# A change to a kernel

A Trainium2 kernel in raw Bass. Each change is traced through the code before it is run; then its result is given, and at the end why.

## The inputs

From the reference program:

~~~python
kernel_name = 'mk_conv_preact_d1_conv_nchw256_r4_664ca6'
_drawn_inputs = setup_inputs
def setup_inputs(seed: int=0):
    np.random.seed(seed)
    _w = jnp.asarray
    def _rec_inputs():
        import jax
        import jax.numpy as jnp
        _gk = jax.random.key(seed)
        x = -0.0003929 + 0.9999 * jax.random.normal(jax.random.fold_in(_gk, 1), (16, 64, 16, 16), jnp.float32)
        return x
    x = _rec_inputs()
    def _L0_conv_setup():
        import jax, jax.numpy as jnp
        import numpy as np
        HEADS = 8
        DIM_HEAD = 16
        DIM = 64
        HIDDEN = HEADS * DIM_HEAD
        EPS = 1e-05
        def group_norm(x, w, b, groups, eps=EPS):
            B, C, H, W = x.shape
            xg = x.reshape(B, groups, C // groups, H, W)
            mu = xg.mean(axis=(2, 3, 4), keepdims=True)
            var = xg.var(axis=(2, 3, 4), keepdims=True)
            xg = (xg - mu) * jax.lax.rsqrt(var + eps)
            x = xg.reshape(B, C, H, W)
            return x * w[None, :, None, None] + b[None, :, None, None]
        key = jax.random.key(seed)
        ks = jax.random.split(key, 4)
        B, H, W = (16, 16, 16)
        x = jax.random.normal(ks[0], (B, DIM, H, W), dtype=jnp.float32)
        qkv_w = jax.random.normal(ks[1], (3 * HIDDEN, DIM), dtype=jnp.float32) * 0.02
        qkv_b = jnp.zeros((3 * HIDDEN,), dtype=jnp.float32)
        out_w = jax.random.normal(ks[2], (DIM, HIDDEN), dtype=jnp.float32) * 0.02
        out_b = jnp.zeros((DIM,), dtype=jnp.float32)
        gn1_w = jnp.ones((DIM,), dtype=jnp.float32)
        gn1_b = jnp.zeros((DIM,), dtype=jnp.float32)
        gn2_w = jnp.ones((DIM,), dtype=jnp.float32)
        gn2_b = jnp.zeros((DIM,), dtype=jnp.float32)
        return {'x': x, 'gn1_w': gn1_w, 'gn1_b': gn1_b, 'qkv_w': qkv_w, 'qkv_b': qkv_b, 'out_w': out_w, 'out_b': out_b, 'gn2_w': gn2_w, 'gn2_b': gn2_b}
    _L0_conv_all = _L0_conv_setup()
    _L0_conv_in = {k: v for k, v in _L0_conv_all.items() if k in ('gn1_w', 'gn1_b', 'qkv_w', 'qkv_b', 'out_w', 'out_b', 'gn2_w', 'gn2_b')}
    del _L0_conv_all
    return {'x': x, 'L0_conv_gn1_w': _L0_conv_in['gn1_w'], 'L0_conv_gn1_b': _L0_conv_in['gn1_b'], 'L0_conv_qkv_w': _L0_conv_in['qkv_w'], 'L0_conv_qkv_b': _L0_conv_in['qkv_b'], 'L0_conv_out_w': _L0_conv_in['out_w'], 'L0_conv_out_b': _L0_conv_in['out_b'], 'L0_conv_gn2_w': _L0_conv_in['gn2_w'], 'L0_conv_gn2_b': _L0_conv_in['gn2_b']}
def setup_inputs(seed=0):
    import zlib
    import numpy as np
    out = dict(_drawn_inputs(seed))
    spreads = {'L0_conv_gn1_w': (1.0, 0.6),
     'L0_conv_gn1_b': (0.0, 0.507),
     'L0_conv_qkv_b': (0.0, 0.1),
     'L0_conv_out_b': (0.0, 0.1),
     'L0_conv_gn2_w': (1.0, 0.2),
     'L0_conv_gn2_b': (0.0, 0.1)}
    factors = {'L0_conv_qkv_w': 3.233}
    for name, (base, spread) in spreads.items():
        noise = np.random.default_rng([zlib.crc32(name.encode()), seed]).standard_normal(out[name].shape)
        drawn = base * np.exp(spread * noise) if base else spread * noise
        out[name] = jnp.asarray(drawn.astype(out[name].dtype))
    for name, factor in factors.items():
        out[name] = (out[name] * factor).astype(out[name].dtype)
    return out
~~~

## The kernel

This version passes the check below. Parts that the changes do not touch are left out, as marked.

~~~python
import numpy as np
import concourse.bass as bass
import concourse.mybir as mybir
# ... lines 4 to 10 stand in the diff
IMAGES, CHANNELS, SIDE = 16, 64, 16
PIX = SIDE * SIDE
HEADS, DIM = 8, 16
HIDDEN = HEADS * DIM
PAIRS = IMAGES // 2
P = 2 * CHANNELS
CHUNKS = PIX // 128
BLOCKS = 2 * CHUNKS
GROUPS = 32
GROUP_CH = CHANNELS // GROUPS
# ... lines 21 to 30 stand in the diff
            return ctx.enter_context(nc.sbuf_tensor(name, shape, dt))
# ... lines 32 to 49 stand in the diff
        dev2 = sb("dev2", [P, PAIRS])
        gvar = sb("gvar", [P, PAIRS])
        pow_in = sb("pow_in", [P, PAIRS, 2])
        rstd = sb("rstd", [P, PAIRS, 2])
        minus_half = sb("minus_half", [P, 2 * PAIRS])
        coef_a = sb("coef_a", [P, PAIRS])
        mean_a = sb("mean_a", [P, PAIRS])
        coef_b = sb("coef_b", [P, PAIRS])
        coef_p = sb("coef_p", [P, PAIRS])
        mean_r = sb("mean_r", [P, PAIRS])
        rest0 = sb("rest0", [P, PAIRS])
        xn = sb("xn", [P, 2, PIX])
        split = sb("split", [P, 2, 2, PIX], F32R)
        xt = sb("xt", [P, 2, 2, PIX], F32R)
        kmx = sb("kmx", [128, BLOCKS * HEADS])
        ek = sb("ek", [128, 2, BLOCKS * HIDDEN])
        tree = sb("tree", [128, BLOCKS * HEADS, 8])
        tree2 = sb("tree2", [128, BLOCKS * HEADS, 4])
        tree3 = sb("tree3", [128, BLOCKS * HEADS, 2])
        ks = sb("ks", [128, 2, BLOCKS * HEADS])
        rks = sb("rks", [128, BLOCKS * HEADS])
        vs = sb("vs", [128, 2, BLOCKS * HIDDEN])
        nqmax = sb("nqmax", [HIDDEN, 2, 2])
        eq = sb("eq", [HIDDEN, 2, 2, PIX])
        qs = sb("qs", [HIDDEN, 2, 2])
        rq = sb("rq", [HIDDEN, 2, 2])
        ctxm = sb("ctxm", [HIDDEN, 2, HIDDEN])
        fold = sb("fold", [HIDDEN, 2, 2, CHANNELS])
        ostat = sb("ostat", [P, 6])
        omv = sb("omv", [P, 2, 2])
        cdev = sb("cdev", [P, 2])
        msq = sb("msq", [P, 2])
        ve = sb("ve", [P, 2])
        orstd = sb("orstd", [P, 2])
        obc = sb("obc", [P, 1])
        tm = sb("tm", [P, 2])
        coef_q = sb("coef_q", [P, 2])
        coef_r = sb("coef_r", [P, 2])
        tt = sb("tt", [P, 2, PIX])
        res = sb("res", [P, 2, PIX])
        def bank(name, shape):
            return ctx.enter_context(nc.psum_tensor(name, shape, F32))
        kv_ps = [bank(f"kv_ps{u}", [128, BLOCKS, 2, HEADS, DIM]) for u in range(2)]
        q_ps = bank("q_ps", [128, 2, PIX])
        c_ps = bank("c_ps", [128, 512])
        o_ps = [bank(f"o_ps{u}", [128, 512]) for u in range(2)]
# ... lines 96 to 104 stand in the diff
        b_step = sem("b_step")
        b_ready = sem("b_ready")
        obc_done, obc_ready = sem("obc_done"), sem("obc_ready")
        xstat_ready, xmv_ready, gavg_done = sem("xstat_ready"), sem("xmv_ready"), sem("gavg_done")
# ... lines 109 to 114 stand in the diff
        tree_step = sem("tree_step")
        ksum_ready, rks_ready, vs_ready = sem("ksum_ready"), sem("rks_ready"), sem("vs_ready")
        qmax_ready, qexp_ready, rq_ready = sem("qmax_ready"), sem("qexp_ready"), sem("rq_ready")
        ctx_done, ctxm_ready, fold_done, fold_ready = (
            sem("ctx_done"), sem("ctxm_ready"), sem("fold_done"), sem("fold_ready"))
        out_done, ostat_ready, omv_ready = sem("out_done"), sem("ostat_ready"), sem("omv_ready")
        cen_done, cdev_ready, msq_ready = sem("cen_done"), sem("cdev_ready"), sem("msq_ready")
        var_done, ve_ready, gn2_step, gn2_ready = (
            sem("var_done"), sem("ve_ready"), sem("gn2_step"), sem("gn2_ready"))
        tm_ready = sem("tm_ready")
        tt_ready, res_ready = sem("tt_ready"), sem("res_ready")
# ... lines 126 to 131 stand in the diff
            if not isinstance(value, int) or value > 0:
                eng.wait_ge(semaphore, value)
        def run_pipeline(eng, step, first, steady, last):
            a, b = steady if LOOPS else (last + 1, last + 1)
            for i in range(first, a):
                step(i // 2, i % 2)
            if b > a:
                with eng.Fori(a // 2, b // 2) as j:
                    for i in (a, a + 1):
                        step(j + (i // 2 - a // 2), i % 2)
            for i in range(b, last + 1):
                step(i // 2, i % 2)
        def of(tensor, p):
            return tensor[:, bass.ds(p, 1)]
        block = ctx.enter_context(nc.Block())
        @block.sync
# ... lines 148 to 160 stand in the diff
                    return
# ... lines 162 to 172 stand in the diff
                    return
                wait(sp, res_ready, p + 1)
                sp.dma_start(o_pair[p], res[:, r, :]).then_inc(stored[r], DMA)
            def step(j, u):
                stack(j, u)
                store(j, u)
            run_pipeline(sp, step, -2, (4, 6), PAIRS + 3)
            for u in range(2):
# ... lines 181 to 189 stand in the diff
                    rstd[:, a:b, :], pow_in[:, a:b, :],
                    minus_half[:, 2 * a:2 * b].rearrange("p (a t) -> p a t", t=2),
                    ALU.pow).then_inc(rstd_ready, 1)
            def low_part(j, u):
                p, r, h = at(j, u, 2)
                if not there(p):
                    return
                wait(pool, hi_ready, p + 1)
                nc.gpsimd.tensor_tensor(split[:, r, 1, :], xn[:, r, :], split[:, r, 0, :].bitcast(F32),
                                        ALU.subtract).then_inc(lo_ready, 1)
            def key_sums(j, u):
                p, r, h = at(j, u, 0)
                if not there(p):
                    return
                wait(pool, kexp_ready, p + 1)
                wait(pool, tree_step, 3 * p)
                e = ek[:, r, :].rearrange("p (g d) -> p g d", d=DIM)
                nc.gpsimd.tensor_tensor(tree[:], e[:, :, 0:8], e[:, :, 8:16], ALU.add).then_inc(tree_step, 1)
                pool.wait_ge(tree_step, 3 * p + 1)
                nc.gpsimd.tensor_tensor(tree2[:], tree[:, :, 0:4], tree[:, :, 4:8],
# ... lines 210 to 217 left out
                                        ALU.add).then_inc(ksum_ready, 1)
            def gn2_coefficients(j, u):
                p, r, h = at(j, u, -4)
                if not there(p):
                    return
                wait(pool, ve_ready, p + 1)
                wait(pool, tm_ready, p + 1)
                wait(pool, tt_ready, p - 1)
                nc.gpsimd.tensor_tensor(orstd[:, r:r + 1], ve[:, r:r + 1], minus_half[:, 0:1],
                                        ALU.pow).then_inc(gn2_step, 1)
                pool.wait_ge(gn2_step, 2 * p + 1)
                nc.gpsimd.tensor_tensor(coef_q[:, r:r + 1], orstd[:, r:r + 1], par[:, GN2_W:GN2_W + 1],
                                        ALU.mult).then_inc(gn2_step, 1)
                pool.wait_ge(gn2_step, 2 * p + 2)
                nc.gpsimd.tensor_scalar(coef_r[:, r:r + 1], tm[:, r:r + 1], coef_q[:, r:r + 1],
                                        of(rest0, p), ALU.mult, ALU.add).then_inc(gn2_ready, 1)
            def step(j, u):
                gn2_coefficients(j, u)
                low_part(j, u)
# ... lines 237 to 256 stand in the diff
                nc.scalar.activation(w_hi[:], w_f[:], ACT.Copy).then_inc(w_step, 1)
            def affine(j, u):
                p, r, h = at(j, u, 2)
                if not there(p):
                    return
                wait(act, coef_ready, 1 if isinstance(p, int) and p < FIRST else 2)
                wait(act, lo_ready, p - 1)
                nc.scalar.activation(xn[:, r, :], x_sb[:, p, :], ACT.Identity, bias=of(coef_b, p),
                                     scale=of(coef_a, p)).then_inc(xn_ready, 1)
            def high_part(j, u):
                p, r, h = at(j, u, 2)
# ... lines 268 to 275 stand in the diff
                    return
                wait(act, ksub_ready, p + 1)
                nc.scalar.activation(ek[:, r, :], ek[:, r, :], ACT.Exp).then_inc(kexp_ready, 1)
            def query_exp(j, u):
                p, r, h = at(j, u, 0)
                if not there(p):
                    return
                wait(act, qmax_ready, p + 1)
                wait(act, out_done, p - 1)
                wait(act, rq_ready, p - 1)
                for image in range(2):
                    last = nc.scalar.activation(eq[:, r, image, :], q_ps[:, image, :], ACT.Exp,
                                                bias=nqmax[:, r, image:image + 1],
                                                accum_out=qs[:, r, image:image + 1])
                last.then_inc(qexp_ready, 1)
            def fold_copy(j, u):
                p, r, h = at(j, u, -2)
                if not there(p):
                    return
                wait(act, fold_done, p + 1)
                wait(act, rq_ready, p + 1)
                wait(act, out_done, p - 1)
                for image in range(2):
                    last = nc.scalar.activation(fold[:, r, image, :],
                                                fold_ps[:, image * CHANNELS:(image + 1) * CHANNELS],
                                                ACT.Copy, scale=rq[:, r, image:image + 1])
                last.then_inc(fold_ready, 1)
            def normalise(j, u):
                p, r, h = at(j, u, -4)
                if not there(p):
                    return
                wait(act, gn2_ready, p + 1)
                wait(act, res_ready, p - 1)
                nc.scalar.activation(tt[:, r, :], o_ps[r][:, 0:PIX], ACT.Identity,
                                     bias=coef_r[:, r:r + 1], scale=coef_q[:, r:r + 1]).then_inc(tt_ready, 1)
            def step(j, u):
                affine(j, u)
                high_part(j, u)
                normalise(j, u)
# ... lines 315 to 340 stand in the diff
                            ins = nc.tensor.matmul(kv_ps[r][:, image * CHUNKS + chunk, :, :, :], pixels,
                                                   w[:, HIDDEN:3 * HIDDEN], start=False,
                                                   stop=(chunk == CHUNKS - 1 and w is w_lo),
                                                   skip_group_check=True)
                ins.then_inc(kv_done, 1)
            def queries(j, u):
# ... lines 347 to 353 stand in the diff
                                 skip_group_check=True)
                for w in (w_hi, w_lo):
                    ins = nc.tensor.matmul(q_ps[:, :, :], w[:, 0:HIDDEN], xt[:, r, :, :], start=False,
                                           stop=(w is w_lo), skip_group_check=True)
                ins.then_inc(q_done, 1)
            def context(j, u):
                p, r, h = at(j, u, -1)
                if not there(p):
                    return
                wait(pe, vs_ready, p + 1)
                wait(pe, fold_ready, p)
                for blk in range(BLOCKS):
                    image, chunk = divmod(blk, CHUNKS)
                    cols = slice(blk * HIDDEN, (blk + 1) * HIDDEN)
                    ins = nc.tensor.matmul(ctx_ps[:, image * HIDDEN:(image + 1) * HIDDEN],
                                           vs[:, r, cols], ek[:, r, cols],
                                           start=(blk == 0), stop=(chunk == CHUNKS - 1), skip_group_check=True)
                ins.then_inc(ctx_done, 1)
            def folds(j, u):
                p, r, h = at(j, u, -2)
                if not there(p):
                    return
                wait(pe, ctxm_ready, p + 1)
                for image in range(2):
                    ins = nc.tensor.matmul(fold_ps[:, image * CHANNELS:(image + 1) * CHANNELS],
                                           ctxm[:, image, :], wo_sb[:], start=False, stop=True,
                                           skip_group_check=True)
                ins.then_inc(fold_done, 1)
            def outputs(j, u):
                p, r, h = at(j, u, -2)
                if not there(p):
                    return
                wait(pe, fold_ready, p + 1)
                wait(pe, tt_ready, p - 1)
                for image in range(2):
                    ins = nc.tensor.matmul(o_ps[r][image * CHANNELS:(image + 1) * CHANNELS, 0:PIX],
                                           fold[:, r, image, :], eq[:, r, image, :], start=True, stop=True)
                ins.then_inc(out_done, 1)
            def centre(j, u):
                p, r, h = at(j, u, -3)
                if not there(p):
                    return
                wait(pe, omv_ready, p + 1)
                nc.tensor.matmul(o_ps[r][:, MEAN:MEAN + 1], mats[:, CENTER, :], omv[:, r, 0:1],
                                 start=True, stop=True).then_inc(cen_done, 1)
            def variance(j, u):
                p, r, h = at(j, u, -3)
                if not there(p):
                    return
                wait(pe, msq_ready, p + 1)
                nc.tensor.matmul(o_ps[r][:, VAR:VAR + 1], mats[:, AVG_IMAGE, :], msq[:, r:r + 1],
# ... lines 405 to 441 stand in the diff
                dve.wait_ge(gavg_done, g + 1)
                nc.vector.tensor_tensor(dev[:, a:b], xmv[:, a:b, 0], avg[:, :, 0],
                                        ALU.subtract).then_inc(gn_step, 1)
                dve.wait_ge(gn_step, s + 1)
                nc.vector.tensor_tensor(dev2[:, a:b], dev[:, a:b], dev[:, a:b], ALU.mult).then_inc(gn_step, 1)
                dve.wait_ge(gn_step, s + 2)
                nc.vector.tensor_tensor(gvar[:, a:b], dev2[:, a:b], avg[:, :, 1], ALU.add).then_inc(gn_step, 1)
                dve.wait_ge(gn_step, s + 3)
# ... lines 450 to 455 stand in the diff
                                        ALU.mult).then_inc(gn_step, 1)
                nc.vector.tensor_scalar(coef_p[:, a:b], rstd[:, a:b, 0], 1.0, None, ALU.add)
                nc.vector.tensor_tensor(mean_r[:, a:b], rstd[:, a:b, 0], avg[:, :, 0],
                                        ALU.mult).then_inc(gn_step, 1)
                dve.wait_ge(gn_step, s + 5)
                nc.vector.tensor_tensor(mean_a[:, a:b], coef_a[:, a:b], avg[:, :, 0],
                                        ALU.mult).then_inc(gn_step, 1)
                nc.vector.tensor_scalar(rest0[:, a:b], mean_r[:, a:b], -1.0, par[:, GN2_B:GN2_B + 1],
                                        ALU.mult, ALU.add)
# ... lines 465 to 495 stand in the diff
                return kv_ps[r][:, :, 0, :, :]
            def values_of(r):
                return kv_ps[r][:, :, 1, :, :]
            def per_head(t):
                return t.rearrange("p (b g d) -> p b g d", b=BLOCKS, g=HEADS)
            def spread(t):
                return t.rearrange("p (b g) -> p b g", b=BLOCKS).unsqueeze(3).broadcast_to(
                    [128, BLOCKS, HEADS, DIM])
            def key_max(j, u):
                p, r, h = at(j, u, 0)
                if not there(p):
                    return
                wait(dve, kv_done, p + 1)
                wait(dve, ksub_ready, p)
                nc.vector.tensor_reduce(kmx[:], keys_of(r), AX.X, ALU.max).then_inc(kmax_ready, 1)
            def key_shift(j, u):
                p, r, h = at(j, u, 0)
                if not there(p):
                    return
                wait(dve, kmax_ready, p + 1)
                wait(dve, ctx_done, p - 1)
                nc.vector.tensor_tensor(per_head(ek[:, r, :]), keys_of(r), spread(kmx[:]),
                                        ALU.subtract).then_inc(ksub_ready, 1)
            def query_max(j, u):
                p, r, h = at(j, u, 0)
                if not there(p):
                    return
                wait(dve, q_done, p + 1)
                nc.vector.tensor_reduce(nqmax[:, r, :], q_ps[:, :, :], AX.X, ALU.max,
                                        negate=True).then_inc(qmax_ready, 1)
            def key_norm(j, u):
                p, r, h = at(j, u, -1)
# ... lines 528 to 531 left out
                nc.vector.reciprocal(rks[:], ks[:, r, :]).then_inc(rks_ready, 1)
            def scale_values(j, u):
                p, r, h = at(j, u, -1)
                if not there(p):
                    return
                wait(dve, rks_ready, p + 1)
                wait(dve, ctx_done, p - 1)
                nc.vector.tensor_tensor(per_head(vs[:, r, :]), values_of(r), spread(rks[:]),
                                        ALU.mult).then_inc(vs_ready, 1)
            def mask_context(j, u):
                p, r, h = at(j, u, -2)
                if not there(p):
                    return
                wait(dve, qexp_ready, p + 1)
                wait(dve, fold_ready, p - 1)
                nc.vector.reciprocal(rq[:, r, :], qs[:, r, :]).then_inc(rq_ready, 1)
                wait(dve, ctx_done, p + 1)
                wait(dve, fold_done, p)
                nc.vector.tensor_tensor(ctxm[:], ctx_ps.rearrange("p (i d) -> p i d", i=2),
# ... lines 551 to 570 stand in the diff
            def deviation(j, u):
# ... lines 572 to 577 stand in the diff
            def squared_deviation(j, u):
                p, r, h = at(j, u, -3)
                if not there(p):
                    return
                wait(dve, cdev_ready, p + 1)
                nc.vector.scalar_tensor_tensor(out=msq[:, r:r + 1], in0=cdev[:, r:r + 1],
                                               scalar=cdev[:, r:r + 1], in1=omv[:, r, 1:2],
                                               op0=ALU.mult, op1=ALU.add).then_inc(msq_ready, 1)
                nc.vector.tensor_tensor(tm[:, r:r + 1], cdev[:, r:r + 1], omv[:, r, 0:1],
                                        ALU.subtract).then_inc(tm_ready, 1)
            def variance_eps(j, u):
                p, r, h = at(j, u, -4)
                if not there(p):
                    return
                wait(dve, var_done, p + 1)
                nc.vector.tensor_scalar(ve[:, r:r + 1], o_ps[r][:, VAR:VAR + 1], EPS, None, ALU.add).then_inc(ve_ready, 1)
            def finish(j, u):
                p, r, h = at(j, u, -4)
                if not there(p):
                    return
                wait(dve, tt_ready, p + 1)
                wait(dve, stored[r], DMA * h)
                nc.vector.scalar_tensor_tensor(out=res[:, r, :], in0=x_sb[:, p, :], scalar=of(coef_p, p),
                                               in1=tt[:, r, :], op0=ALU.mult,
# ... lines 602 to 627 stand in the diff
    import concourse.bacc as bacc
    from concourse.bass_utils import run_bass_kernel_spmd
    arr = {k: np.ascontiguousarray(v) for k, v in inputs.items()}
    names = ("gn1_w", "gn1_b", "out_b", "gn2_w", "gn2_b")
    params = np.stack([np.concatenate([arr["L0_conv_" + n]] * 2) for n in names], axis=1)
    c = np.arange(P)
# ... lines 634 to 646 stand in the diff
    args = [nc.dram_tensor(n + "_dram", a.shape, mybir.dt.from_np(a.dtype), kind="ExternalInput").ap()
            for n, a in data.items()]
    out = nc.dram_tensor("out_dram", (IMAGES, CHANNELS, PIX), F32, kind="ExternalOutput").ap()
    attention_kernel(nc, *args, out)
    r = run_bass_kernel_spmd(nc, [{n + "_dram": a for n, a in data.items()}], core_ids=[0])
    return r.results[0]["out_dram"].reshape(IMAGES, CHANNELS, SIDE, SIDE)
~~~

## The check

Each version is built for the chip and then run in the instruction-level simulator with its race detector on. The run must end, and the outputs must be finite and agree with the reference within bounds. A version can fail by a data race, a semaphore race, a deadlock, NaN or inf, wrong values, a read of memory that it has not written, or a refusal by the build. The simulator fills memory that was never written with NaN and refuses most reads of bytes that still belong to an earlier tile.

## Change 1, to the kernel above

~~~diff
--- before.py
+++ after.py
@@ -4,7 +4,6 @@
 from contextlib import ExitStack
 F32 = mybir.dt.float32
 F32R = mybir.dt.float32r
-BF16 = mybir.dt.bfloat16
 ALU = mybir.AluOpType
 ACT = mybir.ActivationFunctionType
 AX = mybir.AxisListType
@@ -21,10 +20,11 @@
 EPS = 1e-5
 QSCALE = DIM ** -0.5
 FIRST = 2
+LOADS = ((0, 2), (2, 5), (5, 8))
 DMA = 16
 GN1_W, GN1_B, OUT_B, GN2_W, GN2_B, PARAMS = range(6)
-AVG_GROUP, CENTER, AVG_IMAGE, HEAD_MASK, MATRICES = range(5)
-def attention_kernel(nc, x, params, w_qkv_t, b_qkv, w_out_t, matrices, out):
+CENTER, AVG_IMAGE, HEAD_MASK, MATRICES = range(4)
+def attention_kernel(nc, x, params, weights, b_qkv, matrices, out):
     ctx = ExitStack()
     with ctx:
         def sb(name, shape, dt=F32):
@@ -32,18 +32,16 @@
         def sem(name):
             return ctx.enter_context(nc.semaphore(name))
         x_sb = sb("x_sb", [P, PAIRS, PIX])
-        par = sb("par", [P, PARAMS])
+        par_avg = sb("par_avg", [P, PARAMS + P])
+        par, avg_group = par_avg[:, 0:PARAMS], par_avg[:, PARAMS:PARAMS + P]
         mats = sb("mats", [P, MATRICES, P])
-        w_f = sb("w_f", [P, 3 * HIDDEN])
+        w_all = sb("w_all", [P, 3 * HIDDEN + CHANNELS])
+        w_f, wo_sb = w_all[:, 0:3 * HIDDEN], w_all[:, 3 * HIDDEN:]
         w_hi = sb("w_hi", [P, 3 * HIDDEN], F32R)
         w_lo = sb("w_lo", [P, 3 * HIDDEN], F32R)
-        wo_sb = sb("wo_sb", [HIDDEN, CHANNELS])
-        brow = sb("brow", [1, 3 * HIDDEN])
-        brest = sb("brest", [1, 2, 3 * HIDDEN])
-        bpart = sb("bpart", [1, 2, 3 * HIDDEN], BF16)
-        bsplit = sb("bsplit", [96, 3 * HIDDEN], BF16)
-        bsplit_kv = sb("bsplit_kv", [96, CHUNKS, 2 * HIDDEN], BF16)
-        ones = sb("ones", [96, 512], BF16)
+        brow = sb("brow", [64, 3 * HIDDEN])
+        bsplit = sb("bsplit", [64, 3 * HIDDEN], F32R)
+        ones = sb("ones", [64, 512], F32R)
         xstat = sb("xstat", [P, PAIRS, 6])
         xmv = sb("xmv", [P, PAIRS, 2])
         dev = sb("dev", [P, PAIRS])
@@ -96,9 +94,9 @@
         MEAN, VAR = PIX, PIX + 1
         ctx_ps = c_ps[:, 0:2 * HIDDEN]
         fold_ps = c_ps[:, 2 * HIDDEN:2 * HIDDEN + 2 * CHANNELS]
-        x_in = [sem(f"x_in{p}") for p in range(PAIRS)]
-        par_in, mats_in, w_in, b_in, wo_in = (sem(n) for n in ("par_in", "mats_in", "w_in", "b_in", "wo_in"))
-        mats2_in = sem("mats2_in")
+        x_in = [sem(f"x_in{n}") for n in range(len(LOADS))]
+        par_in, mats_in, w_in, b_in = (sem(n) for n in ("par_in", "mats_in", "w_in", "b_in"))
+        b_zero = sem("b_zero")
         ones_ready = sem("ones_ready")
         w_step = sem("w_step")
         w_ready = sem("w_ready")
@@ -109,6 +107,7 @@
         gn_step, pow_ready, rstd_ready = sem("gn_step"), sem("pow_ready"), sem("rstd_ready")
         coef_ready = sem("coef_ready")
         xn_ready, hi_ready, lo_ready = sem("xn_ready"), sem("hi_ready"), sem("lo_ready")
+        xt_high = sem("xt_high")
         xt_in = [sem(f"xt_in{u}") for u in range(2)]
         kv_done, q_done = sem("kv_done"), sem("q_done")
         kmax_ready, ksub_ready, kexp_ready = sem("kmax_ready"), sem("ksub_ready"), sem("kexp_ready")
@@ -126,6 +125,8 @@
         stored = [sem(f"stored{u}") for u in range(2)]
         def at(j, u, lag):
             return 2 * j + u + lag, (u + lag) % 2, j + (u + lag) // 2
+        def rows(image):
+            return slice(image * CHANNELS, (image + 1) * CHANNELS)
         def there(p):
             return not isinstance(p, int) or 0 <= p < PAIRS
         def wait(eng, semaphore, value):
@@ -148,13 +149,8 @@
         def _(sp):
             x_pair = x.rearrange("(p b) c n -> p (b c) n", b=2)
             o_pair = out.rearrange("(p b) c n -> p (b c) n", b=2)
-            for p in (0, 1):
-                sp.dma_start(x_sb[:, p, :], x_pair[p]).then_inc(x_in[p], DMA)
-            for half in range(2):
-                sp.dma_start(w_f[half * CHANNELS:(half + 1) * CHANNELS, :], w_qkv_t).then_inc(w_in, DMA)
-            for p in (2, 4, 6):
-                sp.dma_start(x_sb[:, p, :], x_pair[p]).then_inc(x_in[p], DMA)
-            sp.dma_start(wo_sb[:], w_out_t).then_inc(wo_in, DMA)
+            for n, (a, b) in enumerate(LOADS):
+                sp.dma_start(x_sb[:, a:b, :], x_pair[a:b].rearrange("p c n -> c p n")).then_inc(x_in[n], DMA)
             def stack(j, u):
                 p, r, h = at(j, u, 2)
                 if not there(p):
@@ -162,11 +158,8 @@
                 wait(sp, lo_ready, p + 1)
                 wait(sp, q_done, p - 1)
                 for image in range(2):
-                    rows = slice(image * CHANNELS, (image + 1) * CHANNELS)
-                    for part in range(2):
-                        sp.dma_start(
-                            xt[part * CHANNELS:(part + 1) * CHANNELS, r, image, :].bitcast(F32),
-                            split[rows, r, part, :].bitcast(F32)).then_inc(xt_in[r], DMA)
+                    sp.dma_start(xt[rows(1 - image), r, image, :].bitcast(F32),
+                                 split[rows(image), r, 1, :].bitcast(F32)).then_inc(xt_in[r], DMA)
             def store(j, u):
                 p, r, h = at(j, u, -4)
                 if not there(p):
@@ -181,9 +174,21 @@
                 sp.wait_ge(stored[u], DMA * PAIRS // 2)
         @block.gpsimd
         def _(pool):
+            nc.gpsimd.memset(brow[:], 0.0).then_inc(b_zero, 1)
+            pool.wait_ge(b_zero, 1)
+            for row in (0, 32):
+                pool.dma_start(brow[row:row + 1, :], b_qkv).then_inc(b_in, DMA)
             nc.gpsimd.memset(minus_half[:], -0.5)
-            nc.gpsimd.memset(bsplit[:], 0.0)
-            nc.gpsimd.memset(ones[:], 1.0).then_inc(ones_ready, 1)
+            nc.gpsimd.memset(ones[:].bitcast(F32), 1.0).then_inc(ones_ready, 1)
+            def prepare_bias():
+                pool.wait_ge(b_in, 2 * DMA)
+                nc.gpsimd.tensor_scalar(brow[:, 0:HIDDEN], brow[:, 0:HIDDEN], QSCALE, None,
+                                        ALU.mult).then_inc(b_step, 1)
+                pool.wait_ge(b_step, 1)
+                nc.gpsimd.tensor_copy(bsplit[:], brow[:]).then_inc(b_step, 1)
+                pool.wait_ge(b_step, 2)
+                nc.gpsimd.tensor_tensor(bsplit[32:33, :], brow[32:33, :], bsplit[32:33, :].bitcast(F32),
+                                        ALU.subtract).then_inc(b_ready, 1)
             def group_rstd(g, a, b):
                 pool.wait_ge(pow_ready, g + 1)
                 nc.gpsimd.tensor_tensor(
@@ -237,20 +242,17 @@
                 key_sums(j, u)
             pool.wait_ge(par_in, DMA)
             pool.wait_ge(ones_ready, 1)
+            prepare_bias()
             group_rstd(0, 0, FIRST)
-            step(-1, 0)
-            step(-1, 1)
+            low_part(-1, 0)
+            low_part(-1, 1)
             group_rstd(1, FIRST, PAIRS)
             run_pipeline(pool, step, 0, (4, 6), PAIRS + 3)
         @block.scalar
         def _(act):
-            x_pair = x.rearrange("(p b) c n -> p (b c) n", b=2)
-            act.dma_start(mats[:, AVG_GROUP, :], matrices[:, AVG_GROUP, :]).then_inc(mats_in, DMA)
-            act.dma_start(par[:], params).then_inc(par_in, DMA)
-            act.dma_start(brow[:], b_qkv).then_inc(b_in, DMA)
-            for p in (3, 5, 7):
-                act.dma_start(x_sb[:, p, :], x_pair[p]).then_inc(x_in[p], DMA)
-            act.dma_start(mats[:, CENTER:MATRICES, :], matrices[:, CENTER:MATRICES, :]).then_inc(mats2_in, DMA)
+            act.dma_start(par_avg[:], params).then_inc(par_in, DMA)
+            act.dma_start(w_all[:], weights).then_inc(w_in, DMA)
+            act.dma_start(mats[:], matrices).then_inc(mats_in, DMA)
             act.preload_act_table(ACT.Exp)
             def split_weights():
                 act.wait_ge(w_step, 1)
@@ -268,8 +270,12 @@
                 if not there(p):
                     return
                 wait(act, xn_ready, p + 1)
-                wait(act, xt_in[r], 4 * DMA * h)
+                wait(act, xt_in[r], 2 * DMA * h)
                 nc.scalar.activation(split[:, r, 0, :], xn[:, r, :], ACT.Copy).then_inc(hi_ready, 1)
+                wait(act, q_done, p - 1)
+                for image in range(2):
+                    last = nc.scalar.activation(xt[rows(image), r, image, :], xn[rows(image), r, :], ACT.Copy)
+                last.then_inc(xt_high, 1)
             def key_exp(j, u):
                 p, r, h = at(j, u, 0)
                 if not there(p):
@@ -315,26 +321,34 @@
                 fold_copy(j, u)
                 key_exp(j, u)
                 query_exp(j, u)
-            step(-1, 0)
+            affine(-1, 0)
+            high_part(-1, 0)
             split_weights()
-            step(-1, 1)
-            run_pipeline(act, step, 0, (4, 6), PAIRS + 3)
+            affine(-1, 1)
+            high_part(-1, 1)
+            key_exp(0, 0)
+            query_exp(0, 0)
+            affine(0, 0)
+            high_part(0, 0)
+            run_pipeline(act, step, 1, (4, 6), PAIRS + 3)
         @block.tensor
         def _(pe):
             def group_average(g, a, b):
                 pe.wait_ge(xmv_ready, g + 1)
-                nc.tensor.matmul(o_ps[g][:, 0:2 * (b - a)], mats[:, AVG_GROUP, :],
+                nc.tensor.matmul(o_ps[g][:, 0:2 * (b - a)], avg_group,
                                  xmv[:, a:b, :], start=True, stop=True).then_inc(gavg_done, 1)
             def keys_values(j, u):
                 p, r, h = at(j, u, 1)
                 if not there(p):
                     return
-                wait(pe, xt_in[r], 4 * DMA * (h + 1))
+                wait(pe, xt_in[r], 2 * DMA * (h + 1))
+                wait(pe, xt_high, p + 1)
                 wait(pe, vs_ready, p - 1)
                 for image in range(2):
-                    nc.tensor.matmul(kv_ps[r][:, image * CHUNKS:(image + 1) * CHUNKS, :, :, :],
-                                     ones[:, 0:128], bsplit_kv[:], start=True, stop=False,
-                                     skip_group_check=True)
+                    for chunk in range(CHUNKS):
+                        nc.tensor.matmul(kv_ps[r][:, image * CHUNKS + chunk, :, :, :], ones[:, 0:128],
+                                         bsplit[:, HIDDEN:3 * HIDDEN], start=(chunk == 0), stop=False,
+                                         skip_group_check=True)
                     for chunk in range(CHUNKS):
                         pixels = xt[:, r, image, chunk * 128:(chunk + 1) * 128]
                         for w in (w_hi, w_lo):
@@ -347,7 +361,7 @@
                 p, r, h = at(j, u, 0)
                 if not there(p):
                     return
-                wait(pe, xt_in[r], 4 * DMA * (h + 1))
+                wait(pe, xt_in[r], 2 * DMA * (h + 1))
                 wait(pe, qexp_ready, p)
                 nc.tensor.matmul(q_ps[:, :, :], bsplit[:, 0:HIDDEN],
                                  ones[:].rearrange("p (i n) -> p i n", i=2), start=True, stop=False,
@@ -405,37 +419,38 @@
                                  start=True, stop=True).then_inc(var_done, 1)
             def step(j, u):
                 queries(j, u)
+                folds(j, u)
                 centre(j, u)
-                folds(j, u)
+                keys_values(j, u)
                 outputs(j, u)
-                keys_values(j, u)
                 variance(j, u)
                 context(j, u)
-            pe.wait_ge(mats_in, DMA)
+            pe.wait_ge(par_in, DMA)
             group_average(0, 0, FIRST)
             group_average(1, FIRST, PAIRS)
-            pe.wait_ge(mats2_in, DMA)
-            pe.wait_ge(par_in, DMA)
+            pe.wait_ge(mats_in, DMA)
             nc.tensor.matmul(c_ps[:, 0:1], mats[:, CENTER, :], par[:, OUT_B:OUT_B + 1],
                              start=True, stop=True).then_inc(obc_done, 1)
+            pe.wait_ge(ones_ready, 1)
+            pe.wait_ge(b_ready, 1)
+            pe.wait_ge(w_ready, 1)
+            keys_values(-1, 1)
+            queries(0, 0)
             pe.wait_ge(obc_ready, 1)
-            pe.wait_ge(ones_ready, 1)
-            pe.wait_ge(b_ready, 4)
-            pe.wait_ge(w_ready, 1)
-            pe.wait_ge(wo_in, DMA)
-            run_pipeline(pe, step, -1, (3, 7), PAIRS + 2)
+            keys_values(0, 0)
+            run_pipeline(pe, step, 1, (3, 7), PAIRS + 2)
         @block.vector
         def _(dve):
-            def pair_stats(p):
-                dve.wait_ge(x_in[p], DMA)
-                nc.vector.bn_stats(xstat[:, p, :], x_sb[:, p, :]).then_inc(xstat_ready, 1)
-            def group_norm(g, a, b):
-                for p in range(a, b):
-                    pair_stats(p)
+            def channel_stats(g, a, b):
+                for n, (first, last) in enumerate(LOADS):
+                    for p in range(max(a, first), min(b, last)):
+                        dve.wait_ge(x_in[n], DMA)
+                        nc.vector.bn_stats(xstat[:, p, :], x_sb[:, p, :]).then_inc(xstat_ready, 1)
                 for p in range(a, b):
                     dve.wait_ge(xstat_ready, p + 1)
                     ins = nc.vector.bn_aggr(xmv[:, p, :], xstat[:, p, :])
                 ins.then_inc(xmv_ready, 1)
+            def group_variance(g, a, b):
                 n = b - a
                 avg = o_ps[g][:, 0:2 * n].rearrange("p (a t) -> p a t", t=2)
                 s = GN_STEPS * g
@@ -450,6 +465,10 @@
                 nc.vector.tensor_scalar(pow_in[:, a:b, 0], gvar[:, a:b], EPS, None, ALU.add)
                 nc.vector.tensor_scalar(pow_in[:, a:b, 1], gvar[:, a:b], 1.0 + EPS, EPS * EPS,
                                         ALU.mult, ALU.add).then_inc(pow_ready, 1)
+            def group_coefficients(g, a, b):
+                n = b - a
+                avg = o_ps[g][:, 0:2 * n].rearrange("p (a t) -> p a t", t=2)
+                s = GN_STEPS * g
                 dve.wait_ge(rstd_ready, g + 1)
                 dve.wait_ge(par_in, DMA)
                 nc.vector.tensor_scalar(coef_a[:, a:b], rstd[:, a:b, 1], par[:, GN1_W:GN1_W + 1], None,
@@ -465,31 +484,11 @@
                 dve.wait_ge(gn_step, s + 6)
                 nc.vector.tensor_scalar(coef_b[:, a:b], mean_a[:, a:b], -1.0, par[:, GN1_B:GN1_B + 1],
                                         ALU.mult, ALU.add).then_inc(coef_ready, 1)
-            def prepare_bias():
-                dve.wait_ge(b_in, DMA)
-                dve.wait_ge(ones_ready, 1)
-                nc.vector.tensor_scalar(brow[:, 0:HIDDEN], brow[:, 0:HIDDEN], QSCALE, None,
-                                        ALU.mult).then_inc(b_step, 1)
-                dve.wait_ge(b_step, 1)
-                nc.vector.tensor_copy(bsplit[0:1, :], brow[:]).then_inc(b_ready, 1)
-                dve.wait_ge(b_ready, 1)
-                nc.vector.tensor_tensor(brest[:, 0, :], brow[:], bsplit[0:1, :], ALU.subtract).then_inc(b_step, 1)
-                dve.wait_ge(b_step, 2)
-                nc.vector.tensor_copy(bpart[:, 0, :], brest[:, 0, :]).then_inc(b_step, 1)
-                nc.vector.tensor_copy(bsplit[32:33, :], brest[:, 0, :]).then_inc(b_ready, 1)
-                dve.wait_ge(b_step, 3)
-                nc.vector.tensor_tensor(brest[:, 1, :], brest[:, 0, :], bpart[:, 0, :],
-                                        ALU.subtract).then_inc(b_step, 1)
-                dve.wait_ge(b_step, 4)
-                nc.vector.tensor_copy(bsplit[64:65, :], brest[:, 1, :]).then_inc(b_ready, 1)
-                dve.wait_ge(b_ready, 3)
-                nc.vector.tensor_copy(bsplit_kv[:],
-                                      bsplit[:, HIDDEN:3 * HIDDEN].unsqueeze(1).broadcast_to(
-                                          [96, CHUNKS, 2 * HIDDEN])).then_inc(b_ready, 1)
             def prepare_weights():
-                dve.wait_ge(w_in, 2 * DMA)
+                dve.wait_ge(w_in, DMA)
                 nc.vector.tensor_scalar(w_f[:, 0:HIDDEN], w_f[:, 0:HIDDEN], QSCALE, None,
                                         ALU.mult).then_inc(w_step, 1)
+            def low_weights():
                 dve.wait_ge(w_step, 2)
                 nc.vector.tensor_tensor(w_lo[:], w_f[:], w_hi[:].bitcast(F32), ALU.subtract).then_inc(w_ready, 1)
             def keys_of(r):
@@ -551,20 +550,20 @@
                                         mats[:, HEAD_MASK, :].unsqueeze(1).broadcast_to([P, 2, HIDDEN]),
                                         ALU.mult).then_inc(ctxm_ready, 1)
             def output_stats(j, u):
-                p, r, h = at(j, u, -2)
+                p, r, h = at(j, u, -3)
                 if not there(p):
                     return
                 wait(dve, out_done, p + 1)
                 wait(dve, omv_ready, p)
                 nc.vector.bn_stats(ostat[:], o_ps[r][:, 0:PIX]).then_inc(ostat_ready, 1)
             def output_moments_waits(j, u):
-                p, r, h = at(j, u, -2)
+                p, r, h = at(j, u, -3)
                 if not there(p):
                     return
                 wait(dve, ostat_ready, p + 1)
                 wait(dve, tm_ready, p - 1)
             def output_moments(j, u):
-                p, r, h = at(j, u, -2)
+                p, r, h = at(j, u, -3)
                 if not there(p):
                     return
                 nc.vector.bn_aggr(omv[:, r, :], ostat[:]).then_inc(omv_ready, 1)
@@ -572,6 +571,7 @@
                 p, r, h = at(j, u, -3)
                 if not there(p):
                     return
+                wait(dve, obc_ready, 1)
                 wait(dve, cen_done, p + 1)
                 nc.vector.tensor_tensor(cdev[:, r:r + 1], o_ps[r][:, MEAN:MEAN + 1], obc[:],
                                         ALU.add).then_inc(cdev_ready, 1)
@@ -602,26 +602,30 @@
                                                op1=ALU.add).then_inc(res_ready, 1)
             def step(j, u):
                 key_max(j, u)
+                output_stats(j, u)
                 variance_eps(j, u)
+                output_moments_waits(j, u)
                 key_norm(j, u)
+                output_moments(j, u)
                 mask_context(j, u)
                 key_shift(j, u)
                 scale_values(j, u)
                 deviation(j, u)
                 query_max(j, u)
                 squared_deviation(j, u)
-                output_stats(j, u)
-                output_moments_waits(j, u)
                 finish(j, u)
-                output_moments(j, u)
-            group_norm(0, 0, FIRST)
+            channel_stats(0, 0, FIRST)
+            group_variance(0, 0, FIRST)
             prepare_weights()
-            prepare_bias()
-            group_norm(1, FIRST, PAIRS)
+            group_coefficients(0, 0, FIRST)
+            low_weights()
+            channel_stats(1, FIRST, PAIRS)
+            group_variance(1, FIRST, PAIRS)
             dve.wait_ge(obc_done, 1)
             nc.vector.tensor_copy(obc[:], c_ps[:, 0:1]).then_inc(obc_ready, 1)
-            dve.wait_ge(obc_ready, 1)
-            run_pipeline(dve, step, 0, (4, 8), PAIRS + 3)
+            step(0, 0)
+            group_coefficients(1, FIRST, PAIRS)
+            run_pipeline(dve, step, 1, (4, 8), PAIRS + 3)
 GN_STEPS = 6
 LOOPS = True
 def kernel(**inputs):
@@ -634,13 +638,12 @@
     group = (c[:, None] // GROUP_CH == c[None, :] // GROUP_CH) / GROUP_CH
     image = (c[:, None] // CHANNELS == c[None, :] // CHANNELS) / CHANNELS
     heads = c[:, None] // DIM == c[None, :] // DIM
-    matrices = np.stack([group, np.eye(P) - image, image, heads], axis=1).astype(np.float32)
+    matrices = np.stack([np.eye(P) - image, image, heads], axis=1).astype(np.float32)
     data = {
         "x": arr["x"].reshape(IMAGES, CHANNELS, PIX),
-        "params": np.ascontiguousarray(params),
-        "w_qkv_t": np.ascontiguousarray(arr["L0_conv_qkv_w"].T),
+        "params": np.concatenate([params, group.astype(np.float32)], axis=1),
+        "weights": np.concatenate([np.concatenate([arr["L0_conv_qkv_w"].T] * 2), arr["L0_conv_out_w"].T], axis=1),
         "b_qkv": arr["L0_conv_qkv_b"].reshape(1, 3 * HIDDEN),
-        "w_out_t": np.ascontiguousarray(arr["L0_conv_out_w"].T),
         "matrices": matrices,
     }
     nc = bacc.Bacc("TRN2", target_bir_lowering=False, num_devices=1)
~~~

### Trace

1. Hunks in order.
- BF16 removed; `LOADS`; AVG_GROUP leaves `mats`.
- `par_avg`, `w_all` merge buffers; `brow` [64,384] F32; `bsplit`, `ones` [64,..] F32R.
- Semaphores: three `x_in`, `b_zero`, `xt_high`; `rows`.
- SP: three x loads; `stack` copies only the low part, two DMAs.
- Pool: `brow` memset, two `b_in` DMAs, `ones` memset through bitcast, `prepare_bias`; prologue uses `low_part`.
- ACT: three loads; `high_part` writes `xt`; new prologue, pipeline from 1.
- PE: bias matmul per chunk; step reordered; new prologue, pipeline from 1.
- DVE: `group_norm` cut in three; `low_weights`; output statistics at lag -3; `obc_ready` wait in `deviation`; `step(0, 0)` before `group_coefficients(1, ...)`.
- Host: concatenated `params`, `weights`.

2. Counts. `w_in`: one DMA, wait `DMA`. `b_in`: two DMAs, wait `2 * DMA`, the full count. `b_ready`: one increment, wait 1. `xt_in[r]`: two DMAs per pair, so 32 for p=0, 64 for p=2; waits `2 * DMA * (h + 1)` agree. DMAs of p+2 issue only after `q_done >= p+1`, so they cannot fill an earlier count. `gn_step`: group 1 variance waits s+1=7; group 0 coefficients (reaching 6) precede it on DVE.

3. `xt` contents. Image 0: rows 0..63 high (ACT), rows 64..127 low (DMA into `rows(1)` from `split[rows(0), r, 1]`). Image 1 is mirrored. Both halves of `w_f` hold the same weights, so the sum is unchanged. The ACT write waits `q_done >= p-1`; PE runs `keys_values(p-2)` before `queries(p-2)`, covering both readers. `queries(p)` follows `keys_values(p)`, which waited `xt_high >= p+1`.

4. Bias. The memset precedes the DMAs through `b_zero`. Steps chain on `b_step` 1, 2. The subtract rewrites `bsplit[32:33]` in place, both inputs at partition 32, a quadrant start. Row 0 high plus row 32 remainder gives the bias. PSUM: `kv_ps[r]` has 256 columns per block, so an image is one bank. `start=(chunk == 0)` clears that bank's bits once; chunk 1 writes disjoint columns and overwrites, the idiom the Trainium skill gives in "PSUM — Partial Sum Buffer". Values stay right. `ones` is an F32R matmul operand produced by an F32 memset; whether the build demands a rounding producer, the Trainium skill does not say, and no verdict rests on it.

5. Prologue: is there a cycle? DVE `step(0,0)`: `key_max(0)` waits `kv_done >= 1`. PE reaches `keys_values(-1,1)` (p=0) after `group_average(1)` (xmv_ready 2, earlier on DVE), `b_ready`, `w_ready` (`low_weights` after ACT `split_weights`, after `affine(0)` needing coef_ready 1: earlier on DVE), `xt_in[0]` from `low_part(-1,0)`. Pool `group_rstd(1)` waits pow_ready 2, given before `step(0,0)`. `query_max(0)` needs q_done 1, from `queries(0,0)`. ACT: `key_exp(0)` needs ksub 1, `query_exp(0)` qmax 1, both in DVE step 0; `affine(0,0)` is p=2, needs coef_ready 2, right after. Pool `step(0,0)`: `low_part(2)` waits hi_ready 3, then `key_sums(0)`; DVE needs ksum only in step 1. No cycle.

6. Skipped work. PE step 0 held queries(0), keys_values(1), others absent (`context` p=-1). ACT step 0: affine(2), high(2), key_exp(0), query_exp(0). All are issued in the prologues.

7. Steady step i, PE: queries(i), folds(i-2), centre(i-3), kv(i+1), outputs(i-2), variance(i-3), context(i-1). DVE: key_max(i), ostats(i-3), veps(i-4), knorm(i-1), omom(i-3), mask(i-2), kshift(i), scale(i-1), dev(i-3), qmax(i), sqdev(i-3), finish(i-4).
- folds(i-2) needs mask(i-2): inputs ostats(i-3) from outputs at PE step i-1, veps from PE step i-1, ctx(i-2) from PE step i-1.
- centre(i-3) needs omom(i-3), early in DVE step i.
- kv(i+1) needs scale(i-1) (`vs_ready >= i`) and `xt_high >= i+2`, ACT step i-1.
- knorm(i-1) needs Pool step i-1, behind low_part(i+1) and gn2(i-5): earlier steps.
- ACT high(i+2) needs `q_done >= i+1`: first in PE step i. normalise(i-4) needs veps in DVE step i; fold_copy(i-2) needs folds; outputs(i-2) needs both. finish(i-4) last needs tt. No cycle at i=1, 4 or the tail (i=10 on PE, 11 elsewhere).
Loop bounds: DVE (4,8): i=4 gives lag -4 p=0, i=7 gives p=7. ACT first=1: steps 1..3, loop, 6..11. PE (3,7): i=3 lag -3 p=0; i=6 kv p=7. In range.

8. PSUM banks. `o_ps[r]`, pair q: outputs write at step q+2; ostats read; centre after `omv_ready`; dev after `cen_done`; variance after msq; veps; normalise after gn2; outputs(q+2) waits `tt_ready >= q+1`. Chained. Group 1 averages live in `o_ps[1]`, read by `group_coefficients(1)`; outputs(1) waits `fold_ready >= 2`, from ACT after its coef_ready 2 wait. `o_ps[0]`: outputs(0) likewise. `c_ps[:, 0:1]`: context(0) at PE step 1 follows `wait_ge(obc_ready, 1)`. folds(p) versus mask read: `ctxm_ready`. context(i-1) waits `fold_ready >= i-1`, fold_copy(i-2) done.

9. Moved DVE statistics. `ostat`: write waits `omv_ready >= p`. `bn_aggr` follows `ostat_ready >= p+1`, with knorm between the wait and the instruction; the wait still precedes it. `omv[:, r]` rewrite waits `tm_ready >= p-1`; centre(p-2) was observed through `cen_done`. `obc` is read after the new wait.

10. Removed waits. `wo_in`: PE `folds` reads `wo_sb`; `w_ready` follows DVE's `w_in` wait on the same DMA. `mats2_in`: PE waits `mats_in` before the obc matmul; DVE reads HEAD_MASK after `obc_done`. `par_in`: PE waits first; DVE in coefficients; Pool before `prepare_bias`. ACT reads `x_sb[:, p]` after coef_ready, which follows DVE's `x_in` waits for those pairs. `mask_context(0)` at step 2 unaffected.

11. Group 1 temporaries. `coef_p`, `rest0` for pairs 2..7 carry no increment of their own, but later coef_ready covers them on the in-order DVE queue; readers come at steps 6 onward, after many waits. `step(0,0)` touches none of them. `split[:, r, 0]` is no longer read by DMA; Pool's read of p-2 is covered by `affine`'s `lo_ready >= p-1`. `split[:, r, 1]` rewrite by low_part(p): `hi_ready` follows ACT's `xt_in[r] >= 32h` wait, so the earlier DMA has landed. `xn[:, r]`: the new `xt` copy of p-2 reads it; affine(p) rewrites on the same engine, waiting only `lo_ready`, not `xt_high`. For p=2, ACT's earlier wait `ksub_ready >= 1` follows kv(0), which waited `xt_high >= 1`. For p≥3, key_exp(p-3), by way of kv(p-3), only implies `xt_high >= p-2`, covering pair p-3, not p-2. The pair is a write after a read on ScalarE, whose queue the PSUM page states is strict FIFO, with a full step of instructions between. A detector flag here is possible but not certain.

12. Weighing. No certain deadlock, count error or unwritten read was found. The riskiest new access is the ACT read of `xn[rows(image), r, :]` against the later `affine` write; next is the cross-engine `xt` write, closed by `wait(act, q_done, p - 1)` and `wait(pe, xt_high, p + 1)`. The F32R `ones` operand remains an open build risk. The forecast is a pass.

Verdict before the run: it passes the check (chance of passing: 57 in 100).

### Result

The version failed with a data race.

~~~text
RaceCondition: Serialization hazard (Pool instruction with Q7 core 0 reading SBUF partitions 32-47 then Pool instruction with Q7 core 2 reading SBUF partitions 32-47): the earlier instruction is Pool instruction #13 and engine Pool is only synchronized with Pool instructions through #12 when the current instruction issues; two Q7 cores both reading, or both writing, the same 16 SBUF partitions at the same time can corrupt data and hang the Pool engine (seen on trn2 hardware). Make the Pool engine wait for the earlier instruction's completion before it issues the current one.
Earlier instruction:
I-125 :  PL TensorTensor wait:S[b_step]>=2 out=[dt.float32r@bsplit_set+12288:[[384, 1], [1, 384]]] in=[dt.float32@brow_set+12288:[[384, 1], [1, 384]], dt.float32@bsplit_set+12288:[[384, 1], [1, 384]]] op=AluOpType.subtract  update:S[b_ready]++1
Current instruction:
I-127 :  PL TensorTensor wait:S[pow_ready]>=1 out=[dt.float32@rstd_set:[[16, 128], [1, 4]]] in=[dt.float32@pow_in_set:[[16, 128], [1, 4]], dt.float32@minus_half_set:[[16, 128], [1, 4]]] op=AluOpType.pow  update:S[rstd_ready]++1
~~~

## Trying a fix

The earlier instruction, Pool #13, is the subtract that ends `prepare_bias`. Its operands are `bsplit[32:33, :]` and `brow[32:33, :]`; cores are counted from the operand's start partition, so core 0 serves partitions 32-47. The current instruction is the `ALU.pow` of `group_rstd(0, 0, FIRST)`. It starts at partition 0, so core 2 serves 32-47. Its only wait is `pow_ready` at 1, a DVE count that orders nothing after the subtract; the wait on `b_step` at 2 synchronizes Pool only through #12, the copy. The change set this off by moving the bias split to Pool and calling `prepare_bias()` directly before `group_rstd`. Pool must see `b_ready` at 1 before the pow. Between the two calls, one wait covers every later Pool instruction. The other printed Pool compute operands start at partition 0.

~~~diff
--- before.py
+++ after.py
@@ -244,4 +244,5 @@
             pool.wait_ge(ones_ready, 1)
             prepare_bias()
+            pool.wait_ge(b_ready, 1)
             group_rstd(0, 0, FIRST)
             low_part(-1, 0)
~~~

The subtract is the sole incrementer of `b_ready`, so Pool's wait for 1 proves #13 complete and cannot form a new cycle. PE's wait on the same count is unchanged. A hidden fault could still show. The access doubted in step 12 looks covered: `high_part(p-1)` waits `xn_ready` for an `affine` issued after the `xt` copy of pair p-2, before `affine(p)` rewrites `xn`. Accuracy of the two-part F32R bias remains a smaller risk. Chance of passing: 86 in 100.

The patched version passed the check.

The run confirms that the wait on `b_ready` clears the reported pair and that no other fault trips the check; the patched version was not run on a chip. The patch cures the fault: Pool now issues the pow only after the subtract completes. It gives up only the overlap between those two instructions and keeps the whole change. Among the printed Pool compute instructions, only that subtract starts at a partition other than 0. The doubts about accuracy and `xn` did not come true.

## Why change 1 failed

The deciding rule comes from the message: two Q7 cores must not both read, or both write, the same 16 partitions at once. No byte has to be shared. The Trainium skill, "GPSIMD Engine Reference", says that consecutive Pool instructions are no barrier between cores. Before change 1 the bias work at partition 32 ran on DVE. By the message a chip can corrupt data or hang; no chip run is shown.

The trace in hindsight. Step 4 stopped short after a true sentence: "The subtract rewrites `bsplit[32:33]` in place, both inputs at partition 32, a quadrant start." It tested the operands and the values, and did not look at the next Pool instruction. Every earlier step in `prepare_bias` has a Pool wait behind it, and the last has none. Step 2 counted `b_ready` without asking which engine waits.

Step 12 was wrong to name the ACT read of `xn` as the riskiest new access, since its list leaves the Pool pair out. Step 11 left that read to queue order alone, and missed that ACT's own wait on `xn_ready` in `high_part(p-1)` covers it. The `xn` reread and the F32R `ones` operand of steps 4 and 12 both stand in the patched version, so neither trips the check.

To carry over. When work moves onto GpSimd, compare the start partitions of Pool compute instructions, in either order. Where they make two different cores both read, or both write, the same 16 partitions, check that a Pool wait or an explicit Pool drain proves the earlier instruction complete before the later one issues, even when the two share no bytes.
